# A change to a kernel

A Trainium2 kernel in raw Bass. Each change is traced through the code before it is run; then its result is given, and at the end why.

## The inputs

The reference program's inputs, by name, type and shape:

~~~text
x: float32 [8, 256, 1024]
ctx_4096: float32 [8, 256, 1024]
mask_BxS2_bf1: bool [8, 256]
L0_xattn_Wq: float32 [1024, 1024]
L0_xattn_Wout: float32 [1024, 1024]
L0_xattn_ln_gamma: float32 [1024]
L0_xattn_ln_beta: float32 [1024]
~~~

## The kernel

This version passes the check below. Parts that the changes do not touch are left out, as marked.

~~~python
from contextlib import ExitStack
import numpy as np
import concourse.bass as bass
from concourse import mybir
from concourse.alu_op_type import AluOpType as ALU
F32 = mybir.dt.float32
F16 = mybir.dt.float16
U8 = mybir.dt.uint8
I32 = mybir.dt.int32
ACT = mybir.ActivationFunctionType
AX = mybir.AxisListType
B, S, D = 8, 256, 1024
H = 32
DH = D // H
P = 128
KT = D // P
ST = S // P
J = P // DH
G = H // J
LN_EPS = 1e-5
SCALE = float(DH) ** -0.5
W_SCALE = 8.0
M_UNIT = 64.0
PASSES = ((0, 0), (0, 1), (1, 0))
FILLS = 4
STEPS = G * ST
DMA = 16
# ... lines 28 to 30 left out
RSTD_STEPS = 3 + 4 * NEWTON
def xattn(nc, x, ctx_in, mask, wq, wout, gamma, beta, out):
    es = ExitStack()
    with es:
        def sb(name, shape, dt):
            return es.enter_context(nc.sbuf_tensor(name, shape, dt))
        def sem(name):
            return es.enter_context(nc.semaphore(name))
        wqT = sb("wqT", [P, 2, KT, D], F16)
        woT = sb("woT", [P, 2, KT, D], F16)
        q_stack = sb("q_stack", [P, 2, J, G // 2, S], F16)
        k_stack = sb("k_stack", [P, 2, J, G // 2, S], F16)
# ... lines 43 to 56 left out
        beta_b = sb("beta_b", [P, D], F32)
        q_bias = sb("q_bias", [P, KT], F32)
        ident = sb("ident", [P, P], F32)
# ... lines 60 to 63 left out
        mask_u8 = sb("mask_u8", [1, B, S], U8)
        mask_add = sb("mask_add", [1, B, S], F16)
        stats = sb("stats", [P, ST, 2, 6], F32)
        mean_var = sb("mean_var", [P, ST, 2], F32)
        rstd = sb("rstd", [P, ST], F32)
        var_eps = sb("var_eps", [P, ST], F32)
        newton = sb("newton", [P, ST], F32)
        w_nat = probs[:].rearrange("p a t j s -> p (a t) (j s)")
        score = [es.enter_context(nc.psum_tensor(f"score{i}", [P, J, S], F32)) for i in range(2)]
        pv = [es.enter_context(nc.psum_tensor(f"pv{i}", [P, 2, S], F32)) for i in range(2)]
        mm = [es.enter_context(nc.psum_tensor(f"mm{i}", [P, 512], F32)) for i in range(2)]
        gb_in, mask_in = sem("gb_in"), sem("mask_in")
        w_in = [sem(f"w_in{i}") for i in range(4)]
        x_in, c_in, v_in = sem("x_in"), sem("c_in"), sem("v_in")
        res_in = [sem(f"res_in{i}") for i in range(2)]
        out_done = [sem(f"out_done{i}") for i in range(2)]
        row_in, k_in, q_in = sem("row_in"), [sem(f"k_in{i}") for i in range(2)], [sem(f"q_in{i}") for i in range(2)]
# ... lines 81 to 87 stand in the diff
        q_ready, q_hi, q_lo = sem("q_ready"), sem("q_hi"), sem("q_lo")
        s_ready, max_done, mt_ready, m_done = sem("s_ready"), sem("max_done"), sem("mt_ready"), sem("m_done")
# ... lines 90 to 97 stand in the diff
                sp.dma_start(x_nat[:], x[a].rearrange("(c p) d -> p c d", p=P)).then_inc(x_in, DMA)
# ... lines 99 to 106 stand in the diff
            def fill_k_stack(a, h, t_count):
                if t_count is not None:
                    sp.wait_ge(t_ready, t_count)
                for j in range(J):
                    for r, part in enumerate((0, 0, 1)):
                        sp.dma_start(k_stack[DH * r:DH * (r + 1), h, j],
                                     kT[DH * j:DH * (j + 1), part, h * HALF:(h + 1) * HALF, :]).then_inc(k_in[h], DMA)
                sp.dma_start(k_stack[96:97, h].rearrange("o j g s -> o (j g) s"),
                             mask_add[0:1, a, :].unsqueeze(1).to_broadcast([1, J * HALF, S])).then_inc(k_in[h], DMA)
            def fill_q_stack(a, h):
                sp.wait_ge(q_lo, a * FILLS + 2 * h + 2)
                for j in range(J):
                    for r, part in enumerate((0, 1, 0)):
                        sp.dma_start(q_stack[DH * r:DH * (r + 1), h, j],
                                     qT[DH * j:DH * (j + 1), part, h * HALF:(h + 1) * HALF, :]).then_inc(q_in[h], DMA)
                sp.dma_start(q_stack[97:98, h], q_stack[98:99, h]).then_inc(q_in[h], DMA)
            def load_res(c, i):
                if i >= 2:
                    sp.wait_ge(o_done, c * FILLS + i - 1)
                st, nh = i // 2, i % 2
                sp.dma_start(res[:, i % 2, :], x[c, st * P:(st + 1) * P, nh * 512:(nh + 1) * 512]).then_inc(res_in[i % 2], DMA)
            def store_out(c, i):
                sp.wait_ge(o_done, c * FILLS + i + 1)
                st, nh = i // 2, i % 2
                sp.dma_start(out[c, st * P:(st + 1) * P, nh * 512:(nh + 1) * 512], o_buf[:, i % 2, :]).then_inc(out_done[i % 2], DMA)
            def iteration(b, first, last, more):
                if not first:
                    sp.wait_ge(pv_ready, b * G)
                sp.dma_start(v_nat[:], ctx_in[b].rearrange("(c p) d -> p c d", p=P)).then_inc(v_in, DMA)
                if not first:
                    load_res(b - 1, 0)
                    load_res(b - 1, 1)
                    store_out(b - 1, 0)
                    load_res(b - 1, 2)
                    store_out(b - 1, 1)
                    load_res(b - 1, 3)
                    store_out(b - 1, 2)
                sp.wait_ge(m_done, b + 1)
# ... lines 145 to 183 stand in the diff
            iteration(B - 2, False, False, False)
            iteration(B - 1, False, True, False)
            load_res(B - 1, 0)
            load_res(B - 1, 1)
            store_out(B - 1, 0)
            load_res(B - 1, 2)
            store_out(B - 1, 1)
            load_res(B - 1, 3)
            store_out(B - 1, 2)
            store_out(B - 1, 3)
            for i in range(2):
                sp.wait_ge(out_done[i], B * 2 * DMA)
        @block.gpsimd
        def _(pool):
            pool.memset(ident[:], 0.0).then_inc(ident0, 1)
            pool.wait_ge(ident0, 1)
            pool.affine_select(out=ident[:], in_=ident[:], compare_op=ALU.not_equal, fill=1.0, base=0,
                               pattern=[[-1, P]], channel_multiplier=1).then_inc(ident_ok, 1)
            pool.wait_ge(gb_in, 2 * DMA)
# ... lines 203 to 208 stand in the diff
                    if not (first and g == 0):
                        pool.wait_ge(pv_ready, b * G + g)
                    pool.tensor_tensor(psum_t[:], probs[:, g % 2, 0], probs[:, g % 2, 1], ALU.add).then_inc(padd_done, 1)
            iteration(0, True)
            with pool.Fori(1, B) as b:
# ... lines 214 to 234 stand in the diff
                    g, tt = 2 * i + n // 2, n % 2
                    last = pe.transpose(pv[i % 2][:, n // 2, tt * P:(tt + 1) * P], c_nat[:, tt, g * P:(g + 1) * P], ident[:])
                last.then_inc(kt_ready, 1)
            def z_transposes(a, i):
# ... lines 239 to 245 stand in the diff
                    k, st = 2 * i + n // 2, n % 2
                    last = pe.transpose(pv[i % 2][:, n // 2, st * P:(st + 1) * P], x_nat[:, st, k * P:(k + 1) * P], ident[:])
                last.then_inc(zt_ready, 1)
            Q_MM = 2 * KT * 3
            def q_matmuls(a, lo, hi, c):
                for u in range(lo, hi):
                    i, v = divmod(u, Q_MM)
                    m2, v2 = divmod(v, KT * 3)
                    k, p = divmod(v2, 3)
                    if u == 0:
                        pe.wait_ge(z_lo, (a + 1) * FILLS)
                    if v == 0 and i >= 2:
# ... lines 258 to 263 stand in the diff
                                     start=(v2 == 0), stop=(v2 == KT * 3 - 1))
                    if v == Q_MM - 1:
                        last.then_inc(q_ready, 1)
            O_MM = KT * 3
            def o_matmuls(c, lo, hi, q_before):
                for u in range(lo, hi):
                    i, v = divmod(u, O_MM)
# ... lines 271 to 276 stand in the diff
                    elif v == 0 and q_before:
                        pe.wait_ge(q_lo, (c + 1) * FILLS + i + 3)
                    elif v == 0:
                        pe.wait_ge(o_done, (c - 1) * FILLS + i + 3)
                    ap, wp = PASSES[p]
                    last = pe.matmul(mm[i % 2][:], aT[:, ap, k, st * P:(st + 1) * P], woT[:, wp, k, nh * 512:(nh + 1) * 512],
                                     start=(v == 0), stop=(v == O_MM - 1))
                    if v == O_MM - 1:
                        last.then_inc(o_ready, 1)
            def scores_s(b, n, first):
                g, st = n // 2, n % 2
                h, gl = divmod(g, HALF)
                if n in (0, STEPS // 2):
                    pe.wait_ge(k_in[g // HALF], (b + 1) * STACK_DMAS * DMA)
                    pe.wait_ge(q_in[g // HALF], (b + 1) * STACK_DMAS * DMA)
                if n >= 2:
                    pe.wait_ge(max_done, b * STEPS + n - 1)
# ... lines 294 to 300 stand in the diff
                last.then_inc(s_ready, 1)
            def max_transposes(b, last_batch):
                pe.wait_ge(max_done, (b + 1) * STEPS)
# ... lines 304 to 310 stand in the diff
            def scores_t(b, n):
                g, tt = n // 2, n % 2
                h, gl = divmod(g, HALF)
                if n == 0:
                    pe.wait_ge(m_in, (b + 1) * DMA)
                if n < 2:
                    pe.wait_ge(max_done, b * STEPS + STEPS - 1 + n)
                else:
                    pe.wait_ge(exp_done, b * STEPS + n - 1)
                for j in range(J):
                    last = pe.matmul(score[n % 2][:, j, :], k_stack[:, h, j, gl, tt * P:(tt + 1) * P], q_stack[:, h, j, gl, :],
                                     start=True, stop=True)
                last.then_inc(t_ready, 1)
            def probs_times_v(b, g, last_batch):
                pe.wait_ge(exp_done, b * STEPS + 2 * g + 2)
                if g == 0:
# ... lines 327 to 333 stand in the diff
                    pe.wait_ge(att_done, b * G + g - 1)
                for tt in range(ST):
                    for j in range(J):
                        pe.matmul(pv[g % 2][DH * j:DH * (j + 1), 0, :], v_nat[:, tt, g * P + DH * j:g * P + DH * (j + 1)],
                                  probs[:, g % 2, tt, j, :], start=(tt == 0), stop=(tt == ST - 1), skip_group_check=True)
                pe.wait_ge(padd_done, b * G + g + 1)
                for j in range(J):
# ... lines 341 to 377 stand in the diff
            with pe.Fori(1, B - 1) as b:
                iteration(b, False, False)
            iteration(B - 1, False, True)
# ... lines 381 to 392 stand in the diff
                    act.wait_ge(k_in[i // 2], a * STACK_DMAS * DMA)
                act.activation(kT[:, 0, 2 * i:2 * i + 2, :], pv[i % 2][:], ACT.Copy).then_inc(k_hi, 1)
            def z_split(a, i):
                act.wait_ge(zt_ready, a * FILLS + i + 1)
                if i == 0 and not (isinstance(a, int) and a == 0):
                    act.wait_ge(q_ready, a * FILLS)
                act.activation(zT[:, 0, 2 * i:2 * i + 2, :], pv[i % 2][:], ACT.Copy).then_inc(z_hi, 1)
            def q_split(a, i):
                act.wait_ge(q_ready, a * FILLS + i + 1)
                if i % 2 == 0 and not (isinstance(a, int) and a == 0):
                    act.wait_ge(q_in[i // 2], a * STACK_DMAS * DMA)
                for m2 in range(2):
                    m = 2 * i + m2
                    last = act.activation(qT[:, 0, m, :], mm[i % 2][:, m2 * S:(m2 + 1) * S], ACT.Identity, bias=q_bias[:, m:m + 1])
                last.then_inc(q_hi, 1)
            def exp_step(b, n, first):
                g, tt = n // 2, n % 2
                act.wait_ge(t_ready, b * STEPS + n + 1)
                if tt == 0 and not (first and g < 2):
                    act.wait_ge(pv_ready, b * G + g - 1)
                act.activation(probs[:, g % 2, tt], score[n % 2][:], ACT.Exp, scale=SCALE / W_SCALE).then_inc(exp_done, 1)
            def att_split(b, g, first):
                act.wait_ge(att_done, b * G + g + 1)
                if g == 0 and not first:
# ... lines 417 to 450 stand in the diff
            iteration(B - 1, False, True)
        @block.vector
        def _(dve):
            def q_bias_of(m):
                if m:
                    dve.wait_ge(bias_done, m)
                dve.wait_ge(w_in[m % 4], (m // 4 + 1) * DMA)
# ... lines 458 to 470 stand in the diff
            def z_split(a, i):
                dve.wait_ge(z_hi, a * FILLS + i + 1)
                dve.tensor_tensor(zT[:, 1, 2 * i:2 * i + 2, :], pv[i % 2][:], zT[:, 0, 2 * i:2 * i + 2, :], ALU.subtract).then_inc(z_lo, 1)
            def q_split(a, i):
                dve.wait_ge(q_hi, a * FILLS + i + 1)
                for m2 in range(2):
                    m = 2 * i + m2
                    last = dve.scalar_tensor_tensor(out=qT[:, 1, m, :], in0=mm[i % 2][:, m2 * S:(m2 + 1) * S], scalar=q_bias[:, m:m + 1],
                                                    in1=qT[:, 0, m, :], op0=ALU.add, op1=ALU.subtract)
                last.then_inc(q_lo, 1)
            def row_stats(a, st):
                if st == 0:
                    dve.wait_ge(x_in, (a + 1) * DMA)
                for h in range(2):
                    last = dve.bn_stats(stats[:, st, h, :], x_nat[:, st, h * 512:(h + 1) * 512])
                last.then_inc(bn_done, 1)
                if st == ST - 1:
                    dve.wait_ge(bn_done, (a + 1) * ST)
            def row_rstd(a):
                for st in range(ST):
                    dve.bn_aggr(mean_var[:, st, :], stats[:, st]).then_inc(aggr_done, 1)
                dve.wait_ge(aggr_done, (a + 1) * ST)
                dve.tensor_scalar(var_eps[:], mean_var[:, :, 1], LN_EPS, None, ALU.add).then_inc(rstd_step, 1)
# ... lines 494 to 496 left out
                dve.tensor_scalar(rstd[:].bitcast(I32), newton[:].bitcast(I32), -1.0, float(0x5F3759DF), ALU.mult, ALU.add).then_inc(rstd_step, 1)
                for k in range(NEWTON):
                    at = a * RSTD_STEPS + 3 + 4 * k
                    dve.wait_ge(rstd_step, at)
                    dve.tensor_tensor(newton[:], rstd[:], rstd[:], ALU.mult).then_inc(rstd_step, 1)
# ... lines 502 to 507 left out
            def normalise(a, st):
                dve.wait_ge(rstd_step, (a + 1) * RSTD_STEPS)
                dve.tensor_scalar(x_nat[:, st], x_nat[:, st], mean_var[:, st, 0:1], rstd[:, st:st + 1],
                                  ALU.subtract, ALU.mult).then_inc(z_done, 1)
            def max_step(b, n):
                g, st = n // 2, n % 2
                dve.wait_ge(s_ready, b * STEPS + n + 1)
                if n == 0 and not (isinstance(b, int) and b == 0):
                    dve.wait_ge(mt_ready, b)
                dve.reduce_max(maxes[:, st, g // HALF, :, g % HALF], score[n % 2][:], AX.X).then_inc(max_done, 1)
            def max_rows(b):
                dve.wait_ge(mt_ready, b + 1)
                if not (isinstance(b, int) and b == 0):
                    dve.wait_ge(m_in, b * DMA)
                dve.tensor_scalar(m_rows[:], pv[0][0:H, 0, :], -1.0 / M_UNIT, None, ALU.mult).then_inc(m_done, 1)
            def divide(b, g, first):
                dve.wait_ge(pv_ready, b * G + g + 1)
                if not (first and g < 1):
                    dve.wait_ge(att_done, b * G + g)
                dve.reciprocal(den[:], pv[g % 2][:, 1, :]).then_inc(den_done, 1)
                dve.wait_ge(den_done, b * G + g + 1)
                if not (first and g < 2):
                    dve.wait_ge(a_lo, b * G + g - 1)
                dve.tensor_tensor(att[:, g % 2], pv[g % 2][:, 0, :], den[:], ALU.mult).then_inc(att_done, 1)
            def att_split(b, g):
                dve.wait_ge(a_hi, b * G + g + 1)
                dve.tensor_tensor(aT[:, 1, g, :], att[:, g % 2], aT[:, 0, g, :], ALU.subtract).then_inc(a_lo, 1)
            def add_residual(c, i):
                dve.wait_ge(o_ready, c * FILLS + i + 1)
                dve.wait_ge(res_in[i % 2], (c * 2 + i // 2 + 1) * DMA)
                if i >= 2:
                    dve.wait_ge(out_done[i % 2], (c * 2 + 1) * DMA)
                elif not (isinstance(c, int) and c == 0):
# ... lines 541 to 610 stand in the diff
def kernel(**inputs):
    import concourse.bacc as bacc
    from concourse.bass_utils import run_bass_kernel_spmd
    nc = bacc.Bacc("TRN2", target_bir_lowering=False, num_devices=1)
    arrays, args = {}, []
    for name in _INS:
        a = np.ascontiguousarray(inputs[name])
        if a.dtype == np.bool_:
            a = a.view(np.uint8)
        arrays[f"in_{name}"] = a
        args.append(nc.dram_tensor(f"in_{name}", a.shape, mybir.dt.from_np(a.dtype), kind="ExternalInput").ap())
    out = nc.dram_tensor("out", (B, S, D), F32, kind="ExternalOutput").ap()
    xattn(nc, *args, out)
    r = run_bass_kernel_spmd(nc, [arrays], core_ids=[0])
    return r.results[0]["out"]
~~~

## The check

Each version is built for the chip and then run in the instruction-level simulator with its race detector on. The run must end, and the outputs must be finite and agree with the reference within bounds. A version can fail by a data race, a semaphore race, a deadlock, NaN or inf, wrong values, a read of memory that it has not written, or a refusal by the build. The simulator fills memory that was never written with NaN and refuses most reads of bytes that still belong to an earlier tile.

## Change 1, to the kernel above

~~~diff
--- before.py
+++ after.py
@@ -81,7 +81,8 @@
         m_in = sem("m_in")
         consts, ident0, ident_ok, gamma_ok, stack0 = sem("consts"), sem("ident0"), sem("ident_ok"), sem("gamma_ok"), sem("stack0")
         mask_f, mask_ok = sem("mask_f"), sem("mask_ok")
-        bias_done, wg_done, wt_ready, w_hi, w_lo = sem("bias_done"), sem("wg_done"), sem("wt_ready"), sem("w_hi"), sem("w_lo")
+        bias_done, wg_done, wq_ready, wq_hi, wq_lo = sem("bias_done"), sem("wg_done"), sem("wq_ready"), sem("wq_hi"), sem("wq_lo")
+        wo_ready, wo_hi, wo_lo = sem("wo_ready"), sem("wo_hi"), sem("wo_lo")
         bn_done, aggr_done, rstd_step, z_done = sem("bn_done"), sem("aggr_done"), sem("rstd_step"), sem("z_done")
         kt_ready, k_hi, k_lo = sem("kt_ready"), sem("k_hi"), sem("k_lo")
         zt_ready, z_hi, z_lo = sem("zt_ready"), sem("z_hi"), sem("z_lo")
@@ -90,8 +91,10 @@
         t_ready, exp_done, padd_done, pv_ready = sem("t_ready"), sem("exp_done"), sem("padd_done"), sem("pv_ready")
         den_done, att_done, a_hi, a_lo = sem("den_done"), sem("att_done"), sem("a_hi"), sem("a_lo")
         o_ready, o_done = sem("o_ready"), sem("o_done")
-        NW = 2 * KT
+        WO_FILLS = 2 * KT
         block = es.enter_context(nc.Block())
+        K_STEPS, Z_STEPS = (1, 2, 9, 10), (3, 4, 5, 6)
+        Q_SPLITS = (1, 4, 6)
         @block.sync
         def _(sp):
             def load_x(a):
@@ -99,8 +102,10 @@
             def load_c(a):
                 sp.dma_start(c_nat[:], ctx_in[a].rearrange("(c p) d -> p c d", p=P)).then_inc(c_in, DMA)
             def load_w(n):
-                if n >= 4:
-                    sp.wait_ge(wt_ready, n - 3)
+                if n >= KT + 4:
+                    sp.wait_ge(wo_ready, 2 * (n - KT - 4) + 2)
+                elif n >= 4:
+                    sp.wait_ge(wq_ready, n - 3)
                 w = wq if n < KT else wout
                 m = n % KT
                 sp.dma_start(w_nat[:, n % 4], w[m * P:(m + 1) * P, :]).then_inc(w_in[n % 4], DMA)
@@ -145,39 +150,44 @@
                 sp.dma_start(q_stack[97:98].rearrange("o h j g s -> o (h j g) s"), m_rows[:]).then_inc(m_in, DMA)
                 if not first:
                     store_out(b - 1, 3)
+                if more:
+                    sp.wait_ge(zt_ready, (b + 2) * FILLS)
+                    load_x(b + 2)
                 if not last:
                     sp.wait_ge(k_lo, (b + 2) * FILLS)
                 if more:
                     load_c(b + 2)
-                    sp.wait_ge(zt_ready, (b + 2) * FILLS)
-                    load_x(b + 2)
                 if not last:
                     fill_k_stack(b + 1, 0, b * STEPS + STEPS // 2)
                     fill_q_stack(b + 1, 0)
                     fill_k_stack(b + 1, 1, b * STEPS + STEPS)
                     fill_q_stack(b + 1, 1)
+            load_w(0)
+            sp.dma_start(beta_b[:], beta.rearrange("(a d) -> a d", a=1).to_broadcast([P, D])).then_inc(gb_in, DMA)
             sp.dma_start(gamma_b[:], gamma.rearrange("(a d) -> a d", a=1).to_broadcast([P, D])).then_inc(gb_in, DMA)
-            sp.dma_start(beta_b[:], beta.rearrange("(a d) -> a d", a=1).to_broadcast([P, D])).then_inc(gb_in, DMA)
+            load_w(1)
+            load_x(0)
+            load_w(2)
+            load_w(3)
             sp.dma_start(mask_u8[:], mask.rearrange("(o b) s -> o b s", o=1)).then_inc(mask_in, DMA)
-            for n in range(4):
+            load_c(0)
+            for n in range(4, KT):
                 load_w(n)
-            load_c(0)
-            load_x(0)
+            sp.wait_ge(z_lo, FILLS)
+            load_x(1)
+            sp.wait_ge(k_lo, FILLS)
+            load_c(1)
             sp.wait_ge(consts, 3)
             sp.wait_ge(stack0, 2)
             sp.dma_start(q_stack[96:97].rearrange("o h j g s -> o (h j g) s"), rows[0:1, 0, :].unsqueeze(1).to_broadcast([1, H, S])).then_inc(row_in, DMA)
             sp.dma_start(k_stack[97:98].rearrange("o h j g s -> o (h j g) s"), rows[0:1, 1, :].unsqueeze(1).to_broadcast([1, H, S])).then_inc(row_in, DMA)
-            for n in range(4, NW):
+            sp.wait_ge(mask_ok, 1)
+            fill_k_stack(0, 0, None)
+            fill_q_stack(0, 0)
+            fill_k_stack(0, 1, None)
+            fill_q_stack(0, 1)
+            for n in range(KT, 2 * KT):
                 load_w(n)
-            sp.wait_ge(k_lo, FILLS)
-            load_c(1)
-            sp.wait_ge(zt_ready, FILLS)
-            load_x(1)
-            sp.wait_ge(mask_ok, 1)
-            for h in range(2):
-                fill_k_stack(0, h, None)
-            for h in range(2):
-                fill_q_stack(0, h)
             iteration(0, True, False, True)
             with sp.Fori(1, B - 2) as b:
                 iteration(b, False, False, True)
@@ -203,6 +213,11 @@
             for m in range(KT):
                 pool.wait_ge(bias_done, m + 1)
                 pool.tensor_tensor(w_nat[:, m % 4], w_nat[:, m % 4], gamma_b[:], ALU.mult).then_inc(wg_done, 1)
+            pool.wait_ge(wg_done, KT)
+            for n, stack in enumerate((q_stack, k_stack)):
+                if n:
+                    pool.wait_ge(stack0, n)
+                pool.memset(stack[96:128].rearrange("p h j g s -> p (h j g s)").bitcast(F32), 0.0).then_inc(stack0, 1)
             def iteration(b, first):
                 for g in range(G):
                     pool.wait_ge(exp_done, b * STEPS + 2 * g + 2)
@@ -214,21 +229,31 @@
                 iteration(b, False)
         @block.tensor
         def _(pe):
-            def w_transposes(n):
-                pe.wait_ge(w_in[n % 4], (n // 4 + 1) * DMA)
-                if n < KT:
-                    pe.wait_ge(wg_done, n + 1)
-                if n >= 2:
-                    pe.wait_ge(w_lo, n - 1)
-                flat = score[n % 2][:].rearrange("p j s -> p (j s)")
+            def wq_transposes(m):
+                pe.wait_ge(w_in[m % 4], (m // 4 + 1) * DMA)
+                pe.wait_ge(wg_done, m + 1)
+                if m >= 2:
+                    pe.wait_ge(wq_lo, m - 1)
+                flat = score[m % 2][:].rearrange("p j s -> p (j s)")
                 for k in range(KT):
-                    last = pe.transpose(flat[:, k * P:(k + 1) * P], w_nat[:, n % 4, k * P:(k + 1) * P], ident[:])
-                last.then_inc(wt_ready, 1)
+                    last = pe.transpose(flat[:, k * P:(k + 1) * P], w_nat[:, m % 4, k * P:(k + 1) * P], ident[:])
+                last.then_inc(wq_ready, 1)
+            def wo_transposes(f):
+                m, h = f // 2, f % 2
+                pe.wait_ge(w_in[m % 4], ((KT + m) // 4 + 1) * DMA)
+                if f < 2:
+                    pe.wait_ge(q_lo, 3 + f)
+                else:
+                    pe.wait_ge(wo_lo, f - 1)
+                for n in range(4):
+                    k = 4 * h + n
+                    last = pe.transpose(mm[f % 2][:, n * P:(n + 1) * P], w_nat[:, m % 4, k * P:(k + 1) * P], ident[:])
+                last.then_inc(wo_ready, 1)
             def k_transposes(a, i, b):
                 if i == 0:
                     pe.wait_ge(c_in, (a + 1) * DMA)
                 if i >= 2:
-                    pe.wait_ge(k_lo, a * FILLS + i - 1)
+                    pe.wait_ge(z_lo, a * FILLS + i + 1)
                 elif b is not None:
                     pe.wait_ge(att_done, b * G)
                 for n in range(4):
@@ -239,7 +264,7 @@
                 if i == 0:
                     pe.wait_ge(z_done, (a + 1) * ST)
                 if i < 2:
-                    pe.wait_ge(k_lo, a * FILLS + i + 3)
+                    pe.wait_ge(k_lo, a * FILLS + i + 1)
                 else:
                     pe.wait_ge(z_lo, a * FILLS + i - 1)
                 for n in range(4):
@@ -258,6 +283,8 @@
                         pe.wait_ge(q_lo, a * FILLS + i - 1)
                     elif v == 0 and c is not None:
                         pe.wait_ge(o_done, c * FILLS + i + 3)
+                    elif v == 0 and not (isinstance(a, int) and a == 0):
+                        pe.wait_ge(wo_lo, WO_FILLS - 1 + i)
                     m = 2 * i + m2
                     wp, zp = PASSES[p]
                     last = pe.matmul(mm[i % 2][:, m2 * S:(m2 + 1) * S], wqT[:, wp, k, m * P:(m + 1) * P], zT[:, zp, k, :],
@@ -271,6 +298,8 @@
                     k, p = divmod(v, 3)
                     st, nh = i // 2, i % 2
                     if u == 0:
+                        pe.wait_ge(a_lo, c * G + G - 1)
+                    if u == (KT - 1) * 3:
                         pe.wait_ge(a_lo, (c + 1) * G)
                     if v == 0 and i >= 2:
                         pe.wait_ge(o_done, c * FILLS + i - 1)
@@ -294,7 +323,7 @@
                 elif not first:
                     pe.wait_ge(exp_done, b * STEPS + n - 1)
                 else:
-                    pe.wait_ge(w_lo, NW - 1 + n)
+                    pe.wait_ge(wq_lo, KT - 1 + n)
                 for j in range(J):
                     last = pe.matmul(score[n % 2][:, j, :], q_stack[:, h, j, gl, st * P:(st + 1) * P], k_stack[:, h, j, gl, :],
                                      start=True, stop=True)
@@ -304,7 +333,7 @@
                 if last_batch:
                     pe.wait_ge(att_done, b * G)
                 else:
-                    pe.wait_ge(z_lo, (b + 1) * FILLS + 3)
+                    pe.wait_ge(k_lo, (b + 1) * FILLS + 3)
                 for st in range(ST):
                     last = pe.transpose(pv[0][0:H, 0, st * P:(st + 1) * P], maxes[:, st].rearrange("p h j g -> p (h j g)"), ident[:])
                 last.then_inc(mt_ready, 1)
@@ -327,7 +356,7 @@
                     pe.wait_ge(v_in, (b + 1) * DMA)
                     pe.wait_ge(m_done, b + 1)
                 elif g == 1 and not last_batch:
-                    pe.wait_ge(z_lo, (b + 2) * FILLS)
+                    pe.wait_ge(k_lo, (b + 2) * FILLS)
                 elif g == 1:
                     pe.wait_ge(att_done, b * G)
                 else:
@@ -341,37 +370,50 @@
                     last = pe.matmul(pv[g % 2][DH * j:DH * (j + 1), 1, :], ones_v[:], psum_t[:, j, :],
                                      start=False, stop=True, skip_group_check=True)
                 last.then_inc(pv_ready, 1)
+            O_AT = [0, 0] + [3 * O_MM * n // 7 for n in range(1, 8)] + [3 * O_MM + 3 * n for n in range(1, 9)]
+            O_AT_LAST = [3 * n for n in range(STEPS + 1)] + [60] + [60 + 9 * g // 2 for g in range(1, G + 1)]
+            Q_AT = [40 + 18 * g for g in range(G)] + [4 * Q_MM]
             def iteration(b, first, last):
                 for n in range(STEPS):
                     scores_s(b, n, first)
-                    if not last and 1 <= n < 5:
-                        k_transposes(b + 1, n - 1, None if first else b)
-                    if not last and 7 <= n < 11:
-                        z_transposes(b + 1, n - 7)
-                    if not first:
-                        o_matmuls(b - 1, 3 * O_MM * n // STEPS, 3 * O_MM * (n + 1) // STEPS, True)
+                    if not last:
+                        if n in K_STEPS:
+                            k_transposes(b + 1, K_STEPS.index(n), None if first else b)
+                        if n in Z_STEPS:
+                            z_transposes(b + 1, Z_STEPS.index(n))
+                    if first:
+                        wo_transposes(n)
+                    else:
+                        at = O_AT_LAST if last else O_AT
+                        o_matmuls(b - 1, at[n], at[n + 1], True)
                 max_transposes(b, last)
-                if not first:
-                    o_matmuls(b - 1, 3 * O_MM, 4 * O_MM, True)
+                if last:
+                    o_matmuls(b - 1, O_AT_LAST[STEPS], O_AT_LAST[STEPS + 1], True)
+                else:
+                    q_matmuls(b + 1, 0, Q_AT[0], None if first else b - 1)
                 for g in range(G):
                     scores_t(b, 2 * g)
                     scores_t(b, 2 * g + 1)
-                    if not last and g < 6:
-                        q_matmuls(b + 1, g * 2 * Q_MM // 3, (g + 1) * 2 * Q_MM // 3, None if first else b - 1)
+                    if last:
+                        o_matmuls(b - 1, O_AT_LAST[STEPS + 1 + g], O_AT_LAST[STEPS + 2 + g], True)
+                    elif g < G - 1:
+                        q_matmuls(b + 1, Q_AT[g], Q_AT[g + 1], None if first else b - 1)
                     if g >= 1:
                         probs_times_v(b, g - 1, last)
+                if not last:
+                    q_matmuls(b + 1, Q_AT[G - 1], Q_AT[G], None if first else b - 1)
                 probs_times_v(b, G - 1, last)
             pe.wait_ge(ident_ok, 1)
-            for n in range(KT):
-                w_transposes(n)
-            for i in range(FILLS):
+            for m in range(KT):
+                wq_transposes(m)
+            for i in (0, 1):
                 k_transposes(0, i, None)
             for i in range(FILLS):
                 z_transposes(0, i)
-            pe.wait_ge(w_lo, KT)
-            for m in range(KT):
-                q_matmuls(0, m * Q_MM // 2, (m + 1) * Q_MM // 2, None)
-                w_transposes(KT + m)
+            for i in (2, 3):
+                k_transposes(0, i, None)
+            pe.wait_ge(wq_lo, KT)
+            q_matmuls(0, 0, 4 * Q_MM, None)
             pe.wait_ge(row_in, 2 * DMA)
             pe.wait_ge(consts, 3)
             iteration(0, True, False)
@@ -381,12 +423,15 @@
             o_matmuls(B - 1, 0, 4 * O_MM, False)
         @block.scalar
         def _(act):
-            def w_split(n):
-                act.wait_ge(wt_ready, n + 1)
-                w = wqT if n < KT else woT
-                m = n % KT
-                act.activation(w[:, 0, :, m * P:(m + 1) * P], score[n % 2][:].rearrange("p j (a o) -> p (j a) o", o=P),
-                               ACT.Copy, scale=W_SCALE).then_inc(w_hi, 1)
+            def wq_split(m):
+                act.wait_ge(wq_ready, m + 1)
+                act.activation(wqT[:, 0, :, m * P:(m + 1) * P], score[m % 2][:].rearrange("p j (a o) -> p (j a) o", o=P),
+                               ACT.Copy, scale=W_SCALE).then_inc(wq_hi, 1)
+            def wo_split(f):
+                m, h = f // 2, f % 2
+                act.wait_ge(wo_ready, f + 1)
+                act.activation(woT[:, 0, 4 * h:4 * h + 4, m * P:(m + 1) * P], mm[f % 2][:].rearrange("p (a o) -> p a o", o=P),
+                               ACT.Copy, scale=W_SCALE).then_inc(wo_hi, 1)
             def k_split(a, i):
                 act.wait_ge(kt_ready, a * FILLS + i + 1)
                 if i % 2 == 0 and not (isinstance(a, int) and a == 0):
@@ -417,34 +462,36 @@
                     act.wait_ge(o_ready, b * FILLS)
                 act.activation(aT[:, 0, g, :], att[:, g % 2], ACT.Copy).then_inc(a_hi, 1)
             def iteration(b, first, last):
-                if not last:
-                    for i in range(FILLS):
-                        k_split(b + 1, i)
-                    for i in range(FILLS):
-                        z_split(b + 1, i)
+                for n in range(STEPS):
+                    if not last:
+                        if n in K_STEPS:
+                            k_split(b + 1, K_STEPS.index(n))
+                        if n in Z_STEPS:
+                            z_split(b + 1, Z_STEPS.index(n))
+                    if first:
+                        wo_split(n)
                 for g in range(G):
+                    if not last and g in Q_SPLITS:
+                        q_split(b + 1, Q_SPLITS.index(g))
                     exp_step(b, 2 * g, first)
                     exp_step(b, 2 * g + 1, first)
-                    if not last and g in (2, 3, 5):
-                        q_split(b + 1, (2, 3, 5).index(g))
                     if g >= 3:
                         att_split(b, g - 3, first)
                 if not last:
                     q_split(b + 1, 3)
-                for g in (G - 2, G - 1):
-                    att_split(b, g - 1, first)
-                att_split(b, G - 1, first)
-            for n in range(KT):
-                w_split(n)
-            for i in range(FILLS):
+                for g in (G - 3, G - 2, G - 1):
+                    att_split(b, g, first)
+            for m in range(KT):
+                wq_split(m)
+            for i in (0, 1):
                 k_split(0, i)
             for i in range(FILLS):
                 z_split(0, i)
+            for i in (2, 3):
+                k_split(0, i)
             act.wait_ge(bias_done, KT)
             for i in range(FILLS):
-                w_split(KT + 2 * i)
                 q_split(0, i)
-                w_split(KT + 2 * i + 1)
             iteration(0, True, False)
             with act.Fori(1, B - 1) as b:
                 iteration(b, False, False)
@@ -458,13 +505,17 @@
                 dve.scalar_tensor_tensor(out=psum_t[:].rearrange("p j s -> p (j s)"), in0=w_nat[:, m % 4], scalar=W_SCALE,
                                          in1=beta_b[:], op0=ALU.mult, op1=ALU.mult,
                                          accum_out=q_bias[:, m:m + 1]).then_inc(bias_done, 1)
-            def w_split(n):
-                dve.wait_ge(w_hi, n + 1)
-                w = wqT if n < KT else woT
-                m = n % KT
+            def wq_split(m):
+                dve.wait_ge(wq_hi, m + 1)
                 at = slice(m * P, (m + 1) * P)
-                dve.scalar_tensor_tensor(out=w[:, 1, :, at], in0=score[n % 2][:].rearrange("p j (a o) -> p (j a) o", o=P),
-                                         scalar=W_SCALE, in1=w[:, 0, :, at], op0=ALU.mult, op1=ALU.subtract).then_inc(w_lo, 1)
+                dve.scalar_tensor_tensor(out=wqT[:, 1, :, at], in0=score[m % 2][:].rearrange("p j (a o) -> p (j a) o", o=P),
+                                         scalar=W_SCALE, in1=wqT[:, 0, :, at], op0=ALU.mult, op1=ALU.subtract).then_inc(wq_lo, 1)
+            def wo_split(f):
+                m, h = f // 2, f % 2
+                dve.wait_ge(wo_hi, f + 1)
+                at = slice(m * P, (m + 1) * P)
+                dve.scalar_tensor_tensor(out=woT[:, 1, 4 * h:4 * h + 4, at], in0=mm[f % 2][:].rearrange("p (a o) -> p a o", o=P),
+                                         scalar=W_SCALE, in1=woT[:, 0, 4 * h:4 * h + 4, at], op0=ALU.mult, op1=ALU.subtract).then_inc(wo_lo, 1)
             def k_split(a, i):
                 dve.wait_ge(k_hi, a * FILLS + i + 1)
                 dve.tensor_tensor(kT[:, 1, 2 * i:2 * i + 2, :], pv[i % 2][:], kT[:, 0, 2 * i:2 * i + 2, :], ALU.subtract).then_inc(k_lo, 1)
@@ -541,70 +592,90 @@
                     dve.wait_ge(out_done[i % 2], c * 2 * DMA)
                 dve.scalar_tensor_tensor(out=o_buf[:, i % 2, :], in0=mm[i % 2][:], scalar=1.0 / W_SCALE, in1=res[:, i % 2, :],
                                          op0=ALU.mult, op1=ALU.add).then_inc(o_done, 1)
-            def iteration(b, first, last):
+            def iteration(b, first, last, more):
                 for n in range(STEPS):
                     max_step(b, n)
                     if not last:
-                        if n < 2:
-                            row_stats(b + 1, n)
-                        if n == 2:
-                            row_rstd(b + 1)
-                        if n in (3, 4):
-                            normalise(b + 1, n - 3)
-                        if 2 <= n < 6:
-                            k_split(b + 1, n - 2)
-                        if 8 <= n < 12:
-                            z_split(b + 1, n - 8)
-                    if not first and n in (6, 11):
-                        add_residual(b - 1, (6, 11).index(n))
+                        if n - 1 in K_STEPS:
+                            k_split(b + 1, K_STEPS.index(n - 1))
+                        if n - 1 in Z_STEPS:
+                            z_split(b + 1, Z_STEPS.index(n - 1))
+                    if first and n >= 1:
+                        wo_split(n - 1)
+                    if not first and n in (O_ADDS_LAST if last else O_ADDS):
+                        add_residual(b - 1, (O_ADDS_LAST if last else O_ADDS).index(n))
                 max_rows(b)
-                if not first:
-                    add_residual(b - 1, 2)
+                if first:
+                    wo_split(STEPS - 1)
+                elif not last:
                     add_residual(b - 1, 3)
                 for g in range(G):
-                    if not last and g in (2, 3, 5):
-                        q_split(b + 1, (2, 3, 5).index(g))
+                    if more and g == 0:
+                        row_stats(b + 2, 0)
+                        row_stats(b + 2, 1)
+                    if not last and g in Q_SPLITS:
+                        q_split(b + 1, Q_SPLITS.index(g))
                     if g >= 2:
                         divide(b, g - 2, first)
+                    if more and g == 1:
+                        row_rstd(b + 2)
+                    if more and g == 2:
+                        normalise(b + 2, 0)
+                        normalise(b + 2, 1)
                     if g >= 3:
                         att_split(b, g - 3)
+                    if last and g == 4:
+                        add_residual(b - 1, 2)
+                divide(b, G - 2, first)
+                att_split(b, G - 3)
+                if last:
+                    add_residual(b - 1, 3)
                 if not last:
                     q_split(b + 1, 3)
-                for g in (G - 2, G - 1):
-                    divide(b, g, first)
-                    att_split(b, g - 1)
+                divide(b, G - 1, first)
+                att_split(b, G - 2)
                 att_split(b, G - 1)
+            O_ADDS, O_ADDS_LAST = (4, 6, 8), (9, 15)
             dve.memset(ones_v[:], 1.0).then_inc(consts, 1)
             dve.memset(rows[0:1, 0, :], 1.0).then_inc(consts, 1)
             dve.memset(rows[0:1, 1, :], M_UNIT).then_inc(consts, 1)
-            dve.memset(q_stack[96:128], 0.0).then_inc(stack0, 1)
-            dve.memset(k_stack[96:128], 0.0).then_inc(stack0, 1)
-            dve.wait_ge(mask_in, DMA)
-            dve.tensor_scalar(mask_add[:], mask_u8[:], -1.0, 3e38, ALU.add, ALU.mult).then_inc(mask_ok, 1)
             dve.wait_ge(gb_in, 2 * DMA)
             for m in range(KT):
                 q_bias_of(m)
+                if m == 2:
+                    row_stats(0, 0)
+                    row_stats(0, 1)
+                if m == 3:
+                    row_rstd(0)
+                if m == 4:
+                    normalise(0, 0)
+                    normalise(0, 1)
                 if m >= 2:
-                    w_split(m - 2)
-            w_split(KT - 2)
-            w_split(KT - 1)
-            row_stats(0, 0)
-            row_stats(0, 1)
-            row_rstd(0)
-            for st in range(ST):
-                normalise(0, st)
-            for i in range(FILLS):
+                    wq_split(m - 2)
+            wq_split(KT - 2)
+            wq_split(KT - 1)
+            for i in (0, 1):
                 k_split(0, i)
             for i in range(FILLS):
                 z_split(0, i)
-            for i in range(FILLS):
-                w_split(KT + 2 * i)
-                q_split(0, i)
-                w_split(KT + 2 * i + 1)
-            iteration(0, True, False)
-            with dve.Fori(1, B - 1) as b:
-                iteration(b, False, False)
-            iteration(B - 1, False, True)
+            for i in (2, 3):
+                k_split(0, i)
+            dve.wait_ge(mask_in, DMA)
+            dve.tensor_scalar(mask_add[:], mask_u8[:], -1.0, 3e38, ALU.add, ALU.mult).then_inc(mask_ok, 1)
+            q_split(0, 0)
+            q_split(0, 1)
+            row_stats(1, 0)
+            row_stats(1, 1)
+            row_rstd(1)
+            q_split(0, 2)
+            for st in range(ST):
+                normalise(1, st)
+            q_split(0, 3)
+            iteration(0, True, False, True)
+            with dve.Fori(1, B - 2) as b:
+                iteration(b, False, False, True)
+            iteration(B - 2, False, False, False)
+            iteration(B - 1, False, True, False)
             for i in range(FILLS):
                 add_residual(B - 1, i)
 _INS = ["x", "ctx_4096", "mask_BxS2_bf1", "L0_xattn_Wq", "L0_xattn_Wout", "L0_xattn_ln_gamma", "L0_xattn_ln_beta"]
~~~

### Trace

1. Hunks in order.
 - Semaphores: `wt_ready/w_hi/w_lo` split into `wq_*` and `wo_*`; `WO_FILLS = 16`; step tables `K_STEPS`, `Z_STEPS`, `Q_SPLITS`.
 - SP: `load_w` waits; `load_x(b + 2)` moved ahead of the `k_lo` wait; prologue reordered, `load_w(8..15)` last.
 - Pool: memsets of `q_stack`/`k_stack` [96:128] as F32.
 - PE: `wq_transposes` on `score`, `wo_transposes` on `mm`; new `pv` and `mm` waits; `o_matmuls` and `q_matmuls` redistributed by `O_AT`, `O_AT_LAST`, `Q_AT`.
 - ACT: splits interleaved with steps, `wo_split` from `mm`.
 - DVE: statistics for b+2, `wo_split`, `O_ADDS`, `O_ADDS_LAST`, residuals 2 and 3 of the last iteration moved into the g part.

2. Weight slots. Is a slot overwritten while it is being read? `load_w(4)` waits `wq_ready` 1, `load_w(11)` waits 8: each is the transposes of n-4. `load_w(12)` waits `wo_ready` 2 and `load_w(15)` waits 8, which are both halves of m=0 and m=3. In `wo_transposes` the wait for m=0 is `(8 // 4 + 1) * 16 = 48`, the third load of slot 0. `w_nat` aliases `probs`, but `exp_step(0, 0)` needs `t_ready` 1, and PE issues that after `wo_transposes(15)`; the Trainium skill's TensorE page says matmuls complete in program order. Closed.

3. Stack memsets. Per partition 2·4·4·256 = 8192 fp16 elements, an even count, so the F32 view covers 4096 words. Both land in SBUF from Pool. SP waits `stack0, 2` before every row DMA and before `fill_q_stack` reads row 98. Pool needs `bias_done` 8, hence weights up to 7, all loaded earlier on SP. No cycle there.

4. `pv` banks. Prologue order is k0, k1, z0..z3, k2, k3. z0 waits `k_lo` 1, z1 waits 2, z2 waits `z_lo` 1, z3 waits 2, k2 waits `z_lo` 3, k3 waits 4. In iteration b the order is the same at steps 1,2,3..6,9,10. `max_transposes` waits `k_lo` (b+1)·4+3, which is k2, the last user of `pv[0]`; g=1 waits `k_lo` (b+2)·4, which is k3 on `pv[1]`. Each reuse has its drain.

5. `mm` banks. `wo_transposes(0)` waits `q_lo` 3 (fill 2, bank 0), f=1 waits 4, f=2 waits `wo_lo` 1. `q_matmuls(1)` waits `wo_lo` 15 then 16. For b=1 onward fill 0 waits `o_done` c·4+3, fill 1 waits c·4+4. `o_matmuls` reads k=7 first at u=21, where the full `a_lo` wait stands. The banks are ordered.

6. `x_nat`. `load_x(1)` follows `z_lo` 4, so `z_transposes(0)` is over. `load_x(b + 2)` follows `zt_ready` (b+2)·4, the transposes of b+1. DVE computes x of b+2 for b=0..5, and SP loads it for b=0..5, so the counts of `x_in` match. For a middle b, DVE's `row_stats(b + 2, 0)` needs `load_x(b + 2)`, which is behind `store_out(b - 1, 3)`, which needs `o_done` for i=3; `add_residual(b - 1, 3)` is placed right after `max_rows(b)`, before the g loop. `O_AT` has 2+7+8 = 17 entries and reaches 96 at index 16, so PE has issued all four fills. No hang in the middle.

7. SP order against middle residuals, b=3. Before `sp.wait_ge(m_done, b + 1)` SP executes `store_out(b - 1, 2)`, which waits `o_done` ≥ 2·4+3 = 11. `O_ADDS = (4, 6, 8)` gives add 2 at step 8, ahead of `max_rows(3)`. `O_AT[8]` = 72, so fill 2 finishes by step 7. SP gets past.

8. The last iteration, b=7, c=6. Does SP's same sequence still find its residual in time? `iteration(B - 1, False, True, False)` has `first` False, so SP runs `store_out(6, 2)`, whose first line is `sp.wait_ge(o_done, c * FILLS + i + 1)`: 24+2+1 = 27. Only after it come `sp.wait_ge(m_done, 8)` and the `m_rows` DMA that raises `m_in` to 8·16 = 128. These printed lines are not changed by the diff.

9. Who raises `o_done` to 27? `O_ADDS_LAST = (9, 15)` gives adds 0 and 1 (counts 25, 26) during the steps. Add 2 is under `if last and g == 4`. Before that DVE runs `divide(7, 0)` at g=2, which waits `pv_ready` 57. PE raises 57 in `probs_times_v(7, 0)`, reached after `scores_t(7, 0)`, whose n=0 case is `pe.wait_ge(m_in, (b + 1) * DMA)`, 128.

10. Could PE or another increment break the ring? `O_AT_LAST` has 48 at index 16 and 60 at index 17, so at the `m_in` wait PE has issued u<60 of fill 2 (48..71); `o_ready` for fill 2 is also missing. `m_in` is incremented only by the SP DMA of `m_rows`, once per batch, and seven batches give 112. `o_done` is incremented only in `add_residual`. So SP waits for DVE, DVE waits for PE, PE waits for SP. The ring does not depend on timing.

11. Remaining places. `Q_AT` runs 40, 58, ..., 166, 192; fill 0 (u<48) ends by g=0 and ACT takes it at g=1; fill 1 ends at 112 in g=3, taken at g=4; fill 2 ends at 148 in g=5, taken at g=6. Consistent. ACT and DVE prologues follow PE's order k0, k1, z, k2, k3. Some Newton lines and lines 43 to 56 are left out, but the ring rests on none of them.

12. Weighing. The bank, slot and operand checks found no earlier race, although a race in the early batches would be met first. The certain fault is the ring at batch 7: SP at `o_done` 27, DVE at `pv_ready` 57, PE at `m_in` 128. The forecast is a deadlock in the last iteration.

Verdict before the run: it deadlocks (chance of passing: 3 in 100).

### Result

The version deadlocked.

~~~text
DeadlockException: Deadlock detected!
simulate(): machine quiescent with 5 timeline(s) still parked — deadlock:
  Core 0: PE waits for SP, SP waits for DVE, DVE waits for PE.
  The program has branches, so an instruction said to be still to come may never run.
  Core 0: PE is stuck at I-2427 (EventSemaphore, just before kernel.py:350): m_in (Sem118) is 112 and must be >= 128. SP I-448 (DMACopy, kernel.py:150) would add 16, but comes 1 instruction after I-446, where SP is stuck.
  Core 0: SP is stuck at I-446 (DMACopy, kernel.py:136): o_done (Sem160) is 26 and must be >= 27. DVE I-4051 (TensorScalarPtr, kernel.py:593) would add 1, but comes 15 instructions after I-4027, where DVE is stuck; 5 more instructions would add to it.
  Core 0: DVE is stuck at I-4027 (EventSemaphore, just before kernel.py:578): pv_ready (Sem154) is 56 and must be >= 57. PE I-2471 (Matmult, kernel.py:370) would add 1, but comes 38 instructions after I-2427, where PE is stuck; 7 more instructions would add to it.
  Core 0: PL is stuck at I-529 (RegisterAlu, just before kernel.py:226): exp_done (Sem152) is 112 and must be >= 114. ACT I-3104 (Activation, kernel.py:458) would add 1, but comes 1 instruction after I-3103, where ACT is stuck; 15 more instructions would add to it.
  Core 0: ACT is stuck at I-3103 (EventSemaphore, just before kernel.py:458): t_ready (Sem151) is 112 and must be >= 113. PE I-2431 (Matmult, kernel.py:350) would add 1, but comes 4 instructions after I-2427, where PE is stuck; 15 more instructions would add to it.
~~~

## Trying a fix

Steps 8 to 10 found this ring: `m_in` 112, `o_done` 26, `pv_ready` 56. SP must send `m_rows` before the last `store_out(b - 1, 2)`. A second ring waits behind it: `att_split(7, 0)` needs `o_ready` 28, but `O_AT_LAST` reaches 96 only at g=7, beyond ACT's blocked exponentials.

~~~diff
--- before.py
+++ after.py
@@ -146,8 +146,11 @@
                     store_out(b - 1, 1)
                     load_res(b - 1, 3)
-                    store_out(b - 1, 2)
+                    if not last:
+                        store_out(b - 1, 2)
                 sp.wait_ge(m_done, b + 1)
                 sp.dma_start(q_stack[97:98].rearrange("o h j g s -> o (h j g) s"), m_rows[:]).then_inc(m_in, DMA)
                 if not first:
+                    if last:
+                        store_out(b - 1, 2)
                     store_out(b - 1, 3)
                 if more:
@@ -372,5 +375,5 @@
                 last.then_inc(pv_ready, 1)
             O_AT = [0, 0] + [3 * O_MM * n // 7 for n in range(1, 8)] + [3 * O_MM + 3 * n for n in range(1, 9)]
-            O_AT_LAST = [3 * n for n in range(STEPS + 1)] + [60] + [60 + 9 * g // 2 for g in range(1, G + 1)]
+            O_AT_LAST = [3 * n for n in range(STEPS + 1)] + [60] + [min(60 + 9 * g, 4 * O_MM) for g in range(1, G + 1)]
             Q_AT = [40 + 18 * g for g in range(G)] + [4 * Q_MM]
             def iteration(b, first, last):
~~~

SP now needs only `o_done` 26 before `m_in` 128; `load_res(6, 3)` stays ahead of it. PE issues 69, 78, 87 and 96 matmuls by g=0 to 3, so ACT's `o_ready` 28 arrives before PE needs `exp_done` 121 at g=5. Fill 3 waits for `o_done` 26, from step 15, so no new ring. The table keeps 26 entries. Remaining risk: a race or wrong values in the last batch, not yet simulated. Chance of passing: 88 in 100.

The patched version passed the check.

The run confirms that the patched version passes, though it was not run on a chip. The patch cures both rings, and gives up the later spread of fill 3 over g=2 to g=7: it now runs over g=1 to g=3. No run tested the second edit alone.

"SP must send" overstates: another place to mend the first ring is `O_AT_LAST`, with 72 matmuls before the `m_in` wait, together with residual 2 right after `max_rows(b)`. "SP now needs only `o_done` 26" omits `sp.wait_ge(m_done, b + 1)`.

## Why change 1 failed

The rule is in the code: each engine executes its queue in order, and a `wait_ge` holds until the count is reached. An increment that stands behind an unmet wait in its own queue can therefore close a ring through other engines.

Before the change, `add_residual(b - 1, 2)` followed `max_rows(b)`, and the steps issued all `3 * O_MM` = 72 matmuls, so SP's early store could finish. The call up to `4 * O_MM` came before the g loop, so ACT's wait before overwriting `aT` was also met. The second ring follows by the code's waits; no run showed it.

A chip would hang too, by the code's waits (not run). The Trainium skill's page on debugging hangs lists an unsatisfiable set of semaphore waits as a cause.

The trace in hindsight. The cause given in the trace is right. Steps 8 to 10 decided it.

The trace did not look at the wait for `o_ready` in ACT's `att_split(7, 0)` against the new `O_AT_LAST`, so it missed the second ring.

Step 11 is false in two numbers. "fill 1 ends at 112" should be 96, and "fill 2 ends at 148" should be 144, since `Q_MM` is 48; 112 and 148 are slice ends in `Q_AT`. The fills still finish in g=3 and g=5.

The result settles step 7: the loop batches did not hang. It also shows that the simulator stopped on no race before batch 7, and the patched version's pass extends that to the whole run. The deciding steps did not rest on left-out lines.

To carry over. When work is moved later in one iteration, follow each engine's order through that iteration separately, and check that no store queued ahead of a DMA waits for work that itself needs that DMA. Then repeat the walk for each other wait on the moved work's counts.
